# A change to a kernel

A Trainium2 kernel in raw Bass. Each change is traced through the code before it is run; then its result is given, and at the end why.

## The inputs

The reference program's inputs, by name, type and shape:

~~~text
L0_attn_x: float32 [8, 512, 128]
L0_attn_norm_w: float32 [128]
L0_attn_in_proj_w: float32 [772, 128]
L0_attn_conv_w: float32 [256, 1, 4]
L0_attn_conv_b: float32 [256]
L0_attn_A_log: float32 [4]
L0_attn_D: float32 [4]
L0_attn_dt_bias: float32 [4]
L0_attn_out_proj_w: float32 [128, 256]
L0_ffn_Wg: float32 [8, 128]
L0_ffn_W1: float32 [8, 512, 128]
L0_ffn_b1: float32 [8, 512]
L0_ffn_Wo: float32 [128, 256]
L0_ffn_bo: float32 [128]
L1_attn_ln_w: float32 [128]
L1_attn_ln_b: float32 [128]
L1_attn_Wh: float32 [128, 512]
L1_attn_bh: float32 [512]
L1_attn_Wqk: float32 [128, 128]
L1_attn_bqk: float32 [128]
L1_attn_qk_w: float32 [4, 128]
L1_attn_qk_b: float32 [4, 128]
L1_attn_rel_table: float32 [32]
L1_attn_Wout: float32 [256, 128]
L1_attn_bout: float32 [128]
L1_ffn_w_gate: int32 [384, 128]
L1_ffn_w_up: int32 [384, 128]
L1_ffn_w_down: int32 [128, 384]
~~~

## The kernel

This version passes the check below. Parts that the changes do not touch are left out, as marked.

~~~python
import concourse.bass as bass
from concourse import mybir
from contextlib import ExitStack
ALU = mybir.AluOpType
ACT = mybir.ActivationFunctionType
AX = mybir.AxisListType
F32 = mybir.dt.float32
F32R = mybir.dt.float32r
BF16 = mybir.dt.bfloat16
I32 = mybir.dt.int32
U32 = mybir.dt.uint32
P = 128
SEQS, TOK = 8, 512
CH = TOK // P
NT = SEQS * CH
# ... lines 16 to 37 left out
def build(nc, x_in, vectors, rows, in_wT, W1T, b1, squares, W4, b4, Wff, out):
    ctx = ExitStack()
    with ctx:
        def sb(name, shape, dt=F32):
            return ctx.enter_context(nc.sbuf_tensor(name, shape, dt))
        def sem(name):
            return ctx.enter_context(nc.semaphore(name))
        X = sb("X", [P, SEQS, CH, P])
        RES = sb("RES", [P, SEQS, CH, P])
        res_shift = sb("res_shift", [P, SEQS, CH])
        res_rstd = sb("res_rstd", [P, SEQS, CH])
        ps = ctx.enter_context(nc.psum_tensor("ps", [P, 8, 512], F32))
        def bank(b):
            return ps[:, b, :]
# ... lines 52 to 55 left out
        earlier = sb("earlier", [P, P], BF16)
# ... lines 57 to 80 left out
        bo_rows, bout_rows = shared[:, 40:168], shared[:, 168:296]
        out_weights = sb("out_weights", [P, 6, P])
        w_out, w_o, w_att = (out_weights[:, 2 * k:2 * k + 2] for k in range(3))
# ... lines 84 to 96 left out
        add = sb("add", [P, CH, P])
        z_cols, near, before = w_in[:, 0:TOK], w_in[:, TOK:TOK + P], w_in[:, TOK + P:TOK + 2 * P]
# ... lines 99 to 124 left out
        both = sb("both", [P, SEQS, CH])
# ... lines 126 to 143 left out
        NC = NT * HEADS
        dt_t, ecum_t, etail_t, dec_t = (sb(n, [P, SEQS, CH, HEADS]) for n in ("dt_t", "ecum_t", "etail_t", "dec_t"))
        expA = sb("expA", [P, HEADS])
        parts = sb("parts", [P, NT, P], BF16)
# ... lines 148 to 187 left out
        accT = sb("accT", [P, 2, 2, P])
# ... lines 189 to 193 left out
        at = sb("at", [P, 2, TOK])
# ... lines 195 to 199 left out
        x_loaded, w1_loaded, weights_loaded, rel_written, rel_loaded = (
            sem(n) for n in ("x_loaded", "w1_loaded", "weights_loaded", "rel_written", "rel_loaded"))
        consts, fillers = sem("consts"), sem("fillers")
        set_v, set_t, set_a, set_g = sem("set_v"), sem("set_t"), sem("set_a"), sem("set_g")
        parts_written, rows_moved, out_stored = sem("parts_written"), sem("rows_moved"), sem("out_stored")
        x_new, stats_made, mv_made, scale_made, z_made = (
# ... lines 206 to 213 stand in the diff
        expA_made, cum_in_psum, cum_copied, parts_made, partsT_in_psum, shifted_made, wlo_made, resD_made = (
            sem(n) for n in ("expA_made", "cum_in_psum", "cum_copied", "parts_made", "partsT_in_psum", "shifted_made",
                             "wlo_made", "resD_made"))
        xs_made, ladd_made, x_final = sem("xs_made"), sem("ladd_made"), sem("x_final")
        taps_made, conv2_made = sem("A_taps"), sem("A_conv2")
        early_loaded, resA_made = sem("early_loaded"), sem("resA_made")
        proj_made, tap_made, conv_made, bc_made, th_made, xc_made, tz_made, gz_made = (
            sem("A_" + n) for n in ("proj", "tap", "conv", "bc", "th", "xc", "tz", "gz"))
        G_made, T_made, D_made, E_made, M_made, dtx_made, btok_made, wdtx_made = (
            sem("A_" + n) for n in ("G", "T", "D", "E", "M", "dtx", "btok", "wdtx"))
        Y_made, y1_made, y_made, S_made, sd_made, st_made, YT_made, yf_made, yg_made, out_made = (
            sem("A_" + n) for n in ("Y", "y1", "y", "S", "sd", "st", "YT", "yf", "yg", "out"))
        logits_made, lg_read, gate_v, gate_a, pick_made, rank_made, rk_read, dest_made, z_cols_made, below_made, z_cols_T = (
            sem("G_" + n) for n in ("logits", "lg", "gate_v", "gate_a", "pick", "rank", "rk", "dest", "z_cols", "below", "z_cols_T"))
        table_v, table_made, back_made, cleared = sem("table_v"), sem("table_made"), sem("back_made"), [sem(f"cleared{g}") for g in range(2)]
        scattered = [sem(f"scattered{k}") for k in range(4)]
        slot_loaded = [sem(f"slot_loaded{k}") for k in range(AHEAD)]
        slot_stored = [sem(f"slot_stored{k}") for k in range(4)]
        zvar_made, zpow_made, rvar_made, rpow_made, ln_step = (
            sem(n) for n in ("zvar", "zpow", "rvar", "rpow", "ln_step"))
        slotT_made, slot_hi, slot_lo, h_made, tanh_made, g_made = (
            sem("S_" + n) for n in ("slotT", "hi", "lo", "h", "tanh", "g"))
        gathered = [sem(f"gathered{k}") for k in range(CH)]
        acc_made, accT_in_psum, accT_made, moe_made = (sem("B_" + n) for n in ("acc", "accTp", "accT", "moe"))
        cproj_made, cact_made, var_made, s1_made, s2_made, lkT_made, lkt_made, att_made = (
            sem("C_" + n) for n in ("proj", "act", "var", "s1", "s2", "lkT", "lkt", "att"))
        kv_made, kvs_made, o_made, og_made, cout_made, cz_made, czb_made = (
            sem("C_" + n) for n in ("kv", "kvs", "o", "og", "out", "cz", "czb"))
        gu_made, sg_made, hf_made, dn_made = (
            sem("D_" + n) for n in ("gu", "sg", "hf", "dn"))
        block = ctx.enter_context(nc.Block())
        def cols(c):
            return slice(c * P, (c + 1) * P)
# ... lines 247 to 266 left out
        def quad_loads(n):
            return 16 * sum(len(quad_tiles(*QUADS[m])) for m in range(n % AHEAD, n + 1, AHEAD))
# ... lines 269 to 276 left out
        def gseqs(g):
            return slice(g * SPLIT, SPLIT + g * (SEQS - SPLIT))
        def gate_at(step):
            return [(i, step - CH * (i + 1)) for i in range(SEQS)]
        def z_ring(stage, i):
            return {0: 0, 1: i % 4, 2: i % 2, 3: 0}[stage]
        SCATTER_AT = {14: ((0, 0),), 15: ((0, 1),), 16: ((0, 2),), 18: ((0, 3), (1, 0)), 19: ((1, 1),), 20: ((1, 2),),
                      22: ((1, 3), (2, 0)), 23: ((2, 1),), 24: ((2, 2),), 26: ((2, 3), (3, 0)), 27: ((3, 1),),
# ... lines 285 to 293 stand in the diff
        @block.sync
# ... lines 295 to 379 left out
        def _(pool):
# ... lines 381 to 395 left out
            def scales(i, done):
                pool.wait_ge(mv_made, (i + 1) * CH)
                pool.wait_ge(scale_made, i)
                pool.wait_ge(xs_made, i)
                m, v = mv[:, :, 0], mv[:, :, 1]
                pool.tensor_scalar(negmean[:], m, -1.0, None, ALU.mult).then_inc(pool_step, 1)
                pool.tensor_scalar(vars_t[:, 0], v, LN_EPS, None, ALU.add).then_inc(pool_step, 1)
                pool.tensor_scalar(vars_t[:, 1], v, 1.0 + RMS_EPS, LN_EPS * RMS_EPS, ALU.mult, ALU.add)\
                    .then_inc(pool_step, 1)
                pool.wait_ge(pool_step, done + 3)
                pool.wait_ge(z_made, i * CH)
                pool.tensor_tensor(rstds[:], vars_t[:], mhalf[:], ALU.pow).then_inc(pool_step, 1)
                pool.wait_ge(pool_step, done + 4)
                pool.tensor_tensor(shift[:], negmean[:], rstds[:, 1], ALU.mult).then_inc(scale_made, 1)
                pool.tensor_copy(x_rstd[:, i, :], rstds[:, 0]).then_inc(xs_made, 1)
                return done + 4
# ... lines 412 to 429 left out
            def gather(t):
                i, c = divmod(t, CH)
                if t in (0, SPLIT * CH):
                    pool.wait_ge(back_made, group(i) + 1)
                    for k in range(4):
                        pool.wait_ge(slot_stored[k], 16 * (PAIRS // 4) * (group(i) + 1))
                if t >= CH:
                    pool.wait_ge(acc_made, t - CH + 1)
                for k in range(2):
                    pool.indirect_dma_start(got[:, c, k], None, g_rows[group(i)],
                                            bass.IndirectOffsetOnAxis(ap=back[:, i, k, c:c + 1], axis=0))\
                        .then_inc(gathered[c], 16)
            def gate(step, place):
# ... lines 443 to 449 stand in the diff
                        scatter(i, c)
            done = scales(0, 0)
# ... lines 452 to 454 left out
            for i in range(1, SEQS):
                done = scales(i, done)
# ... lines 457 to 495 left out
            def convA(i, k):
                if k == 1:
                    pool.wait_ge(tap_made, i * 2 + 2)
                else:
                    pool.wait_ge(conv2_made, i * 3 + k - 1)
                pool.wait_ge(taps_made, i * 3 + k)
                pool.tensor_tensor(u[:, 1, k:], u[:, 1, k:], taps[k - 1][:, 0:TOK - k], ALU.add).then_inc(conv2_made, 1)
            def stepA(i, c, par, first=False, last=False):
                gate(i * CH + c, 0)
# ... lines 505 to 511 left out
                elif c == CH - 1 and not last:
                    decayedA(i + 1, 0)
                if c == 1 and not last:
                    convA(i + 1, 1)
                if not (first and c == 0):
                    gateA(i * CH + c - 1, (c + 3) % CH, par if c > 0 else 1 - par)
                if c == 1 and not last:
                    convA(i + 1, 2)
                    convA(i + 1, 3)
                gate(i * CH + c, 1)
            def gateA(t, c, par):
                pool.wait_ge(yf_made, 2 * t + 2)
                pool.tensor_tensor(yf[:, c % 2], yf[:, c % 2], gz[par][:, :, cols(c)], ALU.mult).then_inc(yg_made, 1)
# ... lines 525 to 527 left out
            for k in range(1, 4):
                convA(0, k)
# ... lines 530 to 539 left out
            gateA(NT - 1, CH - 1, 1)
            for step in range(NT, GATE_END):
                gate(step, 0)
                gate(step, 1)
# ... lines 544 to 557 stand in the diff
                if i + 4 < SEQS:
                    gather((i + 4) * CH)
                    gather((i + 4) * CH + 1)
                power(2 + j // SEQS, j % SEQS)
                if i + 4 < SEQS:
                    gather((i + 4) * CH + 2)
                    gather((i + 4) * CH + 3)
# ... lines 565 to 590 left out
        def _(act):
# ... lines 592 to 596 left out
            def z(stage, i, tiles=range(CH)):
                n = stage * SEQS + i
                if tiles[0] == 0:
                    act.wait_ge(scale_made, n + 1)
                    if stage == 1:
                        act.wait_ge(zT_made, SEQS)
                        if i > 3:
                            act.wait_ge(z_cols_T, i - 3)
                            act.wait_ge(scattered[i % 4], 2 * CH * 16)
                    elif stage == 2 and i < 2:
                        act.wait_ge(z_cols_T, SEQS)
                        act.wait_ge(scattered[i], 2 * CH * 16 * 2)
                    else:
                        act.wait_ge(zT_made, HI_AT[stage] + (i - 1 if stage == 2 else i))
                dst = Zr[z_ring(stage, i)]
                k = 1 if stage in (0, 2) else 0
                for c in tiles:
                    act.activation(dst[:, c], X[:, i, c], ACT.Identity, bias=shift[:, c:c + 1],
                                   scale=rstds[:, k, c:c + 1]).then_inc(z_made, 1)
            def input_z(i, c, made):
                act.activation(z1[:, c], X[:, i, c], ACT.Identity, bias=x_shift[:, i, c:c + 1],
# ... lines 618 to 625 stand in the diff
                        act.activation(z_cols, bank(7), ACT.Copy).then_inc(z_cols_made, 1)
            act.wait_ge(early_loaded, 16 * NEARLY)
# ... lines 628 to 672 left out
            def tanhA(i, half, par, free):
                act.wait_ge((conv_made, conv2_made)[half], i * 3 + 3)
                if free is not None:
                    act.wait_ge(yf_made, free)
                act.activation(xc[par][:, half], u[:, half], ACT.Tanh).then_inc(th_made, 1)
            def bcA(i, n, par):
# ... lines 679 to 682 left out
                elif not isinstance(i, int) or i > 0:
# ... lines 684 to 697 left out
                act.wait_ge(Y_made, i * CH + max(c - 1, 0))
                act.activation(Edec[:, c % 2].rearrange("p h i -> p (h i)"), bank(4), ACT.Exp).then_inc(E_made, 1)
# ... lines 700 to 705 stand in the diff
                    if not first:
                        act.wait_ge(YT_made, i * CH - 1)
# ... lines 708 to 712 left out
                if not last:
                    if c < 2:
                        tapA(i + 1, c)
# ... lines 716 to 723 stand in the diff
            def stageA(i, par, first=False, last=False):
                for c in range(CH):
                    stepA(i, c, par, first, last)
            for half in range(2):
                tanhA(0, half, 0, None)
# ... lines 729 to 749 left out
            def accT_copy(t, b):
                act.wait_ge(accT_in_psum, t + 1)
                if t > 1:
                    act.wait_ge(moe_made, t - 1)
                act.activation(accT[:, t % 2], bank(b)[:, 0:HID].rearrange("p (k n) -> p k n", k=2), ACT.Copy)\
# ... lines 755 to 759 left out
            for n, (g, q) in enumerate(QUADS):
# ... lines 761 to 774 stand in the diff
            def siluC(i, par, n):
# ... lines 776 to 779 left out
                elif n in (1, 4):
# ... lines 781 to 797 left out
            def stageC(i, par, last=False):
# ... lines 799 to 825 left out
                act.wait_ge(resC_made, i)
# ... lines 827 to 839 left out
            def residD(i):
                act.wait_ge(dn_made, i + 1)
                act.activation(RES[:, i].rearrange("p c d -> p (c d)"), bank(7), ACT.Copy).then_inc(resD_made, 1)
# ... lines 843 to 860 left out
        def _(dve):
# ... lines 862 to 865 left out
            def stats(stage, i):
                bn_stats(stage, i)
                bn_aggr(stage, i)
            def scales(stage, i):
                n = stage * SEQS + i
                dve.wait_ge(zpow_made, n - SEQS + 1)
                dve.wait_ge(z_made, n * CH)
                k = 1 if stage == 2 else 0
                if stage == 3:
                    dve.scalar_tensor_tensor(shift[:], mv[:, :, 0], -1.0, rstds[:, k], ALU.mult, ALU.mult)\
                       .then_inc(scale_made, 1)
                else:
                    ln_op(dve.scalar_tensor_tensor(prod[:], mv[:, :, 0], -1.0, rstds[:, k], ALU.mult, ALU.mult))
                    dve.wait_ge(ln_step, steps_ln[0])
                    dve.tensor_scalar(shift[:], prod[:], 1.0, None, ALU.add).then_inc(scale_made, 1)
                if stage == 2:
                    dve.tensor_copy(x_rstd[:, i], rstds[:, 0]).then_inc(xs_made, 1)
                    dve.scalar_tensor_tensor(x_shift[:, i], mv[:, :, 0], -1.0, rstds[:, 0], ALU.mult, ALU.mult)\
                       .then_inc(xs_made, 1)
            def bn_stats(stage, i):
                n = stage * SEQS + i
                dve.wait_ge(mv_made, n * CH)
                if stage > 0:
                    dve.wait_ge(x_new, n - SEQS + 1)
                for c in range(CH):
                    dve.bn_stats(stats_t[:, c], X[:, i, c]).then_inc(stats_made, 1)
            def bn_aggr(stage, i):
                n = stage * SEQS + i
                dve.wait_ge(stats_made, (n + 1) * CH)
                dve.wait_ge(scale_made, n)
                for c in range(CH):
                    dve.bn_aggr(mv[:, c], stats_t[:, c]).then_inc(mv_made, 1)
                if stage > 0:
                    dve.wait_ge(mv_made, (n + 1) * CH)
                    dve.wait_ge(zpow_made, n - SEQS)
                    ins = dve.tensor_scalar(vars_t[:, 0], mv[:, :, 1], LN_EPS, None, ALU.add)
                    if stage == 2:
                        ins = dve.tensor_scalar(vars_t[:, 1], mv[:, :, 1], 1.0 + LN_EPS, LN_EPS * LN_EPS, ALU.mult, ALU.add)
                    ins.then_inc(zvar_made, 1)
            def x_add(stage, i):
                n = RES_AT[stage, i]
                dve.wait_ge(rpow_made, n + 1)
                if stage == 2:
                    ln_op(dve.tensor_tensor(res_rstd[:, i], rtemp[:, 0], weight[:, i], ALU.mult))
                    dve.wait_ge(ln_step, steps_ln[0])
                for c in range(CH):
                    ins = dve.scalar_tensor_tensor(X[:, i, c], RES[:, i, c], res_rstd[:, i, c:c + 1], X[:, i, c],
                                                   ALU.mult, ALU.add)
                ins.then_inc(x_new, 1)
                constant(stage, i)
# ... lines 916 to 928 left out
            def rstats(stage, i):
                rbn_stats(stage, i)
                rbn_aggr(stage, i)
            def rbn_stats(stage, i):
                n = RES_AT[stage, i]
                dve.wait_ge(rmv_made, n * CH)
                if stage == 1:
                    dve.wait_ge(resA_made, (i + 1) * CH)
                elif stage == 2:
                    dve.wait_ge(resB_made, i + 1)
                elif stage == 3:
                    dve.wait_ge(resC_made, i + 1)
                else:
                    dve.wait_ge(resD_made, i + 1)
                for c in range(CH):
                    dve.bn_stats(rstats_t[:, c], RES[:, i, c]).then_inc(rstats_made, 1)
            def rbn_aggr(stage, i):
                n = RES_AT[stage, i]
                dve.wait_ge(rstats_made, (n + 1) * CH)
                dve.wait_ge(rpow_made, n)
                for c in range(CH):
                    dve.bn_aggr(rmv[:, c], rstats_t[:, c]).then_inc(rmv_made, 1)
                dve.wait_ge(rmv_made, (n + 1) * CH)
                ln_op(dve.tensor_copy(means[:, stage - 1, i], rmv[:, :, 0]))
                if stage == 2:
                    ln_op(dve.tensor_tensor(wsquare[:, i], weight[:, i], weight[:, i], ALU.mult))
                    dve.wait_ge(ln_step, steps_ln[0])
                    ln_op(dve.tensor_tensor(wsquare[:, i], wsquare[:, i], rmv[:, :, 1], ALU.mult))
                    dve.wait_ge(ln_step, steps_ln[0])
                    dve.tensor_scalar(rvar[:], wsquare[:, i], LN_EPS, None, ALU.add).then_inc(rvar_made, 1)
                else:
                    dve.tensor_scalar(rvar[:], rmv[:, :, 1], LN_EPS, None, ALU.add).then_inc(rvar_made, 1)
# ... lines 961 to 964 left out
            def gate_logits(i, step):
                dve.wait_ge(YT_made, min(step, NT))
                dve.wait_ge(out_made, min(step - 1, NT))
# ... lines 968 to 1011 left out
            def gate_rows(i, step):
                dve.wait_ge(YT_made, min(step, NT))
                dve.wait_ge(out_made, min(step - 1, NT))
                dve.wait_ge(rank_made, i + 1)
                if i + 1 in (SPLIT, SEQS):
                    dve.tensor_copy(tb[:, 0], bank(2)[:, 3 * P + CH * EXPERTS:3 * P + (CH + 1) * EXPERTS]).then_inc(table_v, 1)
                dve.tensor_tensor(rowbase[:], bank(2)[:, 3 * P:3 * P + CH * EXPERTS].rearrange("p (c e) -> p c e", c=CH),
                                  regions[:, group(i)].unsqueeze(1).to_broadcast([P, CH, EXPERTS]), ALU.add)\
                   .then_inc(rk_read, 1)
            def gate_dests(i):
                dve.wait_ge(rk_read, i + 1)
# ... lines 1023 to 1027 left out
            def slot_table(g):
# ... lines 1029 to 1070 left out
                dve.tensor_tensor(back[:, seqs].rearrange("p s k c -> p (s k c)"),
                                  dest[:, seqs].rearrange("p s k c -> p (s k c)"), right[:, 0:many], ALU.add)\
# ... lines 1073 to 1087 stand in the diff
                    if place == 2 and at == 1:
# ... lines 1089 to 1094 stand in the diff
            stats(0, 0)
            dve.wait_ge(early_loaded, 16 * NEARLY)
            dve.tensor_scalar(w_in[:], w_in[:], normw[:], None, ALU.mult).then_inc(set_v, 1)
            stats(0, 1)
# ... lines 1099 to 1102 left out
            def stage0(i, par, first=False, last=False):
                if not last:
                    if par == 0:
                        dve.wait_ge(x_loaded, (i + 4) * 8)
                    stats(0, i + 2)
# ... lines 1108 to 1119 left out
            def other_weights():
# ... lines 1121 to 1128 left out
                for k in sorted(set(BUCKETS[16:])):
                    first, many = BUCKETS.index(k), BUCKETS.count(k)
# ... lines 1131 to 1137 left out
            cb = lambda a: a.unsqueeze(1).to_broadcast([P, NT, HEADS])
# ... lines 1139 to 1141 left out
            def step(ins):
# ... lines 1143 to 1147 left out
            step(dve.tensor_tensor(th3(sm[:, 0]), dt_raw[:, :, 0], cb(dtb[:]), ALU.add))
            step(dve.tensor_tensor(th3(sm[:, 0]), th3(sm[:, 0]), dt_raw[:, :, 1], ALU.add))
            dve.wait_ge(step_a, 2)
            step(dve.tensor_scalar(sm[:, 5], sm[:, 2], 2.0, None, ALU.add))
            step(dve.reciprocal(sm[:, 6], sm[:, 5]))
            step(dve.tensor_tensor(sm[:, 7], sm[:, 2], sm[:, 6], ALU.mult))
            step(dve.tensor_tensor(sm[:, 5], sm[:, 7], sm[:, 7], ALU.mult))
            step(dve.tensor_scalar(sm[:, 6], sm[:, 5], 1.0 / 15, None, ALU.mult))
# ... lines 1156 to 1163 left out
            def convA(i, k):
                if k == 1:
                    dve.wait_ge(tap_made, i * 2 + 1)
                else:
                    dve.wait_ge(conv_made, i * 3 + k - 1)
                dve.scalar_tensor_tensor(u[:, 0, k:], bank(0)[:, 0:TOK - k], convw[:, 0, 3 - k:4 - k],
                                         u[:, 0, k:], ALU.mult, ALU.add).then_inc(conv_made, 1)
# ... lines 1171 to 1199 left out
            def xcA(i, par, half):
                dve.wait_ge(th_made, i * 2 + half + 1)
                dve.scalar_tensor_tensor(xc[par][:, half], xc[par][:, half], 1.0, u[:, half], ALU.add, ALU.mult)\
                   .then_inc(xc_made, 1)
# ... lines 1204 to 1217 left out
            def decayed(i, c):
                dve.wait_ge(E_made, i * CH + c + 1)
                dve.wait_ge(G_made, i + 1)
                dve.tensor_tensor(Mdec[:, c % 2], Edec[:, c % 2],
                                  bank(5)[:, cols(c)].unsqueeze(1).to_broadcast([P, HEADS, P]), ALU.mult)\
                   .then_inc(M_made, 1)
            def residA(t, i, c):
                dve.wait_ge(out_made, t + 1)
                dve.wait_ge(YT_made, min(t + 2, NT))
                dve.wait_ge(xs_made, i + 1)
                dve.scalar_tensor_tensor(RES[:, i, c], X[:, i, c], x_rstd[:, i, c:c + 1], bank(2)[:, 2 * P:3 * P],
                                         ALU.mult, ALU.add).then_inc(resA_made, 1)
            def yfA(t, c, par, ring):
# ... lines 1231 to 1233 left out
                for half in range(2):
                    dve.scalar_tensor_tensor(yf[:, c % 2, half], xc[par][:, half, cols(c)], dskip[:, half:half + 1],
                                             bank(2)[:, cols(half)], ALU.mult, ALU.add).then_inc(yf_made, 1)
            def stepA(i, c, par, first=False, last=False):
# ... lines 1238 to 1241 left out
                if c > 0:
# ... lines 1243 to 1247 left out
                    if c < CH - 1:
                        dve.wait_ge(S_made, i * 3 + c + 1)
                        dve.wait_ge(sd_made, i * 2 + c)
# ... lines 1251 to 1258 stand in the diff
                gate(t, 1)
                if not (first and c < 2):
                    residA(t - 2, i if c >= 2 else i - 1, (c + 2) % CH)
# ... lines 1262 to 1270 stand in the diff
                    gzA(i + 1, 1 - par, 1)
                gate(t, 2)
# ... lines 1273 to 1275 left out
            convA(0, 3)
            xcA(0, 0, 0)
            xcA(0, 0, 1)
# ... lines 1279 to 1299 left out
            def combine(t):
                i, c = divmod(t, CH)
                dve.wait_ge(gathered[c], 32 * (i + 1))
                if t >= CH:
# ... lines 1304 to 1309 stand in the diff
                    ins = dve.scalar_tensor_tensor(RES[:, i, c], bo_rows[:], both[:, i, c:c + 1], bank(b)[:, cols(c)],
                                                   ALU.mult, ALU.add)
                ins.then_inc(resB_made, 1)
            slot_rest(0)
            residA(NT - 2, SEQS - 1, CH - 2)
            yfA(NT - 1, CH - 1, 1, True)
            slot_gate(0)
# ... lines 1317 to 1325 stand in the diff
                        expert_weights(g)
                    if GFIRST[g] + j > 0:
                        slot_gate(GFIRST[g] + j)
                    if j % 4 == 1 and n + 1 < len(QUADS):
# ... lines 1330 to 1353 stand in the diff
                if not isinstance(i, int) or i > 0:
# ... lines 1355 to 1358 left out
            def residC(i):
                dve.wait_ge(czb_made, i + 1)
                dve.wait_ge(cout_made, i + 1)
                dve.tensor_tensor(RES[:, i], z1[:], bank(5).rearrange("p (c d) -> p c d", c=CH), ALU.add)\
                   .then_inc(resC_made, 1)
# ... lines 1364 to 1367 left out
            def stageC(i, par, last=False):
# ... lines 1369 to 1373 left out
                quad = at[:, 0].rearrange("p (c i) -> p c i", c=CH)
                lin = at[:, 1].rearrange("p (c i) -> p c i", c=CH)
# ... lines 1376 to 1387 left out
                dve.scalar_tensor_tensor(at[:, 0], at[:, 0], 0.0, at[:, 0], ALU.max, ALU.mult).then_inc(att_made, 1)
# ... lines 1389 to 1391 left out
                dve.tensor_tensor(at[:, 0], at[:, 0], at[:, 1], ALU.add).then_inc(att_made, 1)
                j = i + 2
                x_add(2 + j // SEQS, j % SEQS)
                stats(2 + j // SEQS, j % SEQS)
# ... lines 1396 to 1399 left out
                scales(2 + j // SEQS, j % SEQS)
                if moe:
                    residB(i + 3, 4)
                    rstats(2, i + 3)
                if i > 0:
                    rstats(3, i - 1)
# ... lines 1406 to 1419 left out
            x_add(3, 2)
            stats(3, 2)
            residC(SEQS - 1)
            rstats(3, SEQS - 1)
            scales(3, 2)
            def lastD(i):
# ... lines 1426 to 1429 left out
                for c in range(CH):
                    dve.tensor_scalar(last_add[:, c], RES[:, i, c], res_rstd[:, i, c:c + 1], res_shift[:, i, c:c + 1],
                                      ALU.mult, ALU.add).then_inc(ladd_made, 1)
            def stageD(i, par, first=0, last=0):
                for m in range(3):
                    if m == 0 and first < 2 and last < 1:
                        x_add(3, i + 2)
# ... lines 1437 to 1440 left out
                    if m == 0 and first < 2 and last < 1:
                        stats(3, i + 2)
                if first < 2 and last < 2:
                    lo(3, i + 1, ZT_lo[1 - par][:], ZT_hi[1 - par][:])
                if first < 2 and last < 1:
                    scales(3, i + 2)
                if first < 1:
                    lastD(i - 2)
                if first < 2:
                    rstats(4, i - 1)
            for i in range(SEQS):
                stageD(i, i % 2, first=max(2 - i, 0), last=max(i - SEQS + 3, 0) if i > SEQS - 3 else 0)
            rstats(4, SEQS - 1)
# ... lines 1454 to 1459 left out
        def _(pe):
# ... lines 1461 to 1465 left out
            def zT(stage, i, free=None, value=0):
# ... lines 1467 to 1470 left out
                for c in range(CH):
                    ins = pe.transpose(bank(5)[:, cols(c)], Zr[z_ring(stage, i)][:, c], ident[:])
# ... lines 1473 to 1484 stand in the diff
                        pe.wait_ge(pick_made, i + 1)
# ... lines 1486 to 1502 left out
                    if place == 1 and at == 8:
                        pe.wait_ge(z_cols_made, i + 1)
                        pe.wait_ge(rk_read, i)
                        for c in range(CH):
                            ins = pe.matmul(bank(2)[:, 3 * P + c * EXPERTS:3 * P + (c + 1) * EXPERTS], z_cols[:, cols(c)],
                                            wg[:], start=True, stop=True, skip_group_check=True)
                        ins.then_inc(logits_made, 1)
                    if place == 0 and at == 7:
                        pe.wait_ge(z_made, (SEQS + i + 1) * CH)
                        pe.wait_ge(st_made, 3 * min(step // CH + 1, SEQS))
                        pe.wait_ge(z_cols_made, i)
                        for c in range(CH):
                            ins = pe.transpose(bank(7)[:, cols(c)], Zr[i % 4][:, c], ident[:])
                        ins.then_inc(z_cols_T, 1)
            def zt(par, c=None):
                part = slice(0, TOK) if c is None else cols(c)
                return ZT_hi[par][:, part], ZT_lo[par][:, part]
            pe.wait_ge(consts, 5)
            def stage0(i, par):
# ... lines 1522 to 1529 left out
                for c in range(CH):
                    dst = bank(2)[:, 0:2 * NC].rearrange("p (s c r) -> p s c r", s=SEQS, c=CH)[:, i, c]
                    zh, zl = XT_hi[:, i, cols(c)], XT_lo[:, i, cols(c)]
# ... lines 1533 to 1557 left out
            def chunk_in(i, c, par):
# ... lines 1559 to 1563 left out
                for half in range(2):
                    ins = pe.transpose(bank(3)[:, cols(half)], xc[par][:, half, cols(c)], ident[:])
                if c < CH - 1:
                    ins = pe.transpose(bank(3)[:, INNER:INNER + P], Bf[:, cols(c)], ident[:])
# ... lines 1568 to 1571 left out
                for h in range(HEADS):
                    ins = pe.matmul(bank(4)[:, cols(h)], headrows[:, h, :], parts[:, t, :], start=False,
                                    stop=h == HEADS - 1)
                ins.then_inc(D_made, 1)
            def pairsA(i, par):
                pe.wait_ge(bc_made, i * 2 + 2)
                pe.wait_ge(M_made, i * CH)
                for c in range(CH):
                    ins = pe.matmul(bank(5)[:, cols(c)], Bf[:, cols(c)], Cf[par][:, cols(c)], start=True, stop=True)
                ins.then_inc(G_made, 1)
            def outA(t, c):
                pe.wait_ge(yg_made, t + 1)
# ... lines 1584 to 1589 stand in the diff
                pe.wait_ge(y_made, t + 1)
                pe.wait_ge(yf_made, 2 * t)
                for half in range(2):
                    ins = pe.transpose(bank(2)[:, cols(half)], ytok[:, c % 2, cols(half)], ident[:])
                ins.then_inc(YT_made, 1)
            def stepA(i, c, par, first=False, last=False):
# ... lines 1596 to 1598 left out
                gate(t, 0)
# ... lines 1600 to 1604 left out
                if c > 0:
                    pe.wait_ge(st_made, i * 3 + c)
                    ins = pe.matmul(bank(6)[:, INNER:2 * INNER], Cf[par][:, cols(c)], St, start=True, stop=True)
# ... lines 1608 to 1617 left out
                if not last:
                    for k in ((0,), (1,), (2, 3, 4), (5,))[c]:
# ... lines 1620 to 1626 stand in the diff
                    yT_A(t - 1, (c + 3) % CH)
            def stageA(i, par, first=False, last=False):
# ... lines 1629 to 1656 left out
            def slot_T(n):
# ... lines 1658 to 1660 left out
                if n == 0:
                    pe.wait_ge(E_made, NT)
                tiles = quad_tiles(g, q)
                for j in tiles:
                    ins = pe.transpose(bank(4)[:, cols(j % 4)], slot_z[n % AHEAD][:, j % 4], ident[:])
                ins.then_inc(slotT_made, 1)
            def slot_h(n, quad, j, expert):
                if n == 0:
                    pe.wait_ge(gz_made, 2 * SEQS)
                elif n == 2:
                    pe.wait_ge(dtx_made, NT)
                    pe.wait_ge(btok_made, 3 * SEQS)
                elif n == 3:
                    pe.wait_ge(M_made, NT)
                elif n > 3:
# ... lines 1676 to 1682 left out
            def accT_B(t, b):
# ... lines 1684 to 1686 left out
                for h in range(2):
                    ins = pe.transpose(bank(b)[:, cols(h)], acc[:, t % CH, cols(h)], ident[:])
                ins.then_inc(accT_in_psum, 1)
            def moe_out(t, b):
                pe.wait_ge(accT_made, t + 1)
# ... lines 1692 to 1701 stand in the diff
                tiles = quad_tiles(g, q)
                if q == 0:
                    pe.wait_ge(table_made, g + 1)
                _, experts = nc.values_load_multi_w_load_instructions(
# ... lines 1706 to 1714 stand in the diff
                        yT_A(NT - 1, CH - 1)
                    if g == 0 and j == 1:
                        pe.wait_ge(resA_made, NT - 1)
                        outA(NT - 1, CH - 1)
# ... lines 1719 to 1725 stand in the diff
                return w4_hi[:, a:b], w4_lo[:, a:b]
            def projC(i, par, n):
                pe.wait_ge(lo_made, 1 + (SEQS + i))
                if n == 0:
                    pe.wait_ge(lkt_made, i)
                    ins = split3(bank(2), w4p(512, 640), zt(par))
                elif n in (1, 4):
                    pe.wait_ge(cact_made, i * 5)
                    if n == 1 and i > 0:
                        pe.wait_ge(resB_made, min(i + 3, SEQS))
                    if n == 4:
                        pe.wait_ge(kvs_made, i * 3)
                    k = 1 if n == 1 else 0
                    for c in range(2):
                        ins = split3(bank(3 + k)[:, c * HID:(c + 1) * HID], zt(par, 2 * k + c), w4p(0, HID))
# ... lines 1741 to 1751 left out
            def outC(i, left):
                pe.wait_ge(og_made, i * 2 + 2)
                pe.wait_ge(lo_made, left)
                for c in range(CH):
                    for half in range(2):
                        ins = pe.matmul(bank(5)[:, cols(c)], og[:, half, cols(c)], w_att[:, half],
# ... lines 1758 to 1764 left out
            def stageC(i, par, last=False):
# ... lines 1766 to 1771 left out
                    pe.wait_ge(accT_made, 3 * CH)
                for c in range(CH):
                    ins = pe.matmul(bank(6)[:, cols(c)], q[:, 2, cols(c)], q[:, 0, cols(c)], start=True, stop=True)
                ins.then_inc(s1_made, 1)
                if i == 0:
                    pe.wait_ge(resB_made, 3)
                for c in range(CH):
                    ins = pe.matmul(bank(7)[:, cols(c)], q[:, 3, cols(c)], q[:, 1, cols(c)], start=True, stop=True)
                ins.then_inc(s2_made, 1)
                for c in range(CH):
                    ins = pe.transpose(bank(2)[:, cols(c)], q[:, 3, cols(c)], ident[:])
                ins.then_inc(lkT_made, 1)
                pe.wait_ge(cact_made, i * 5 + 5)
                zT(2 + (i + 1) // SEQS, (i + 1) % SEQS, resC_made, max(i - 1, 0))
# ... lines 1786 to 1792 left out
                if moe:
                    moe_out(t, 4)
# ... lines 1795 to 1801 left out
                if moe:
                    moe_out(t + 1, 4)
                    accT_B(t + 3, 1)
                    moe_out(t + 2, 4)
# ... lines 1806 to 1810 left out
                if moe:
                    moe_out(t + 3, 4)
# ... lines 1813 to 1816 left out
                for half in range(2):
                    for c in range(CH):
                        dst = bank(6 + half)[:, cols(c)]
                        ins = pe.matmul(dst, vt[par][:, c, cols(half)], at[:, 0, cols(c)], start=True, stop=c == 0)
                        if c > 0:
                            ins = pe.matmul(dst, kvs[:, c - 1, cols(half)], q[:, 1, cols(c)], start=False, stop=True)
# ... lines 1823 to 1831 left out
            zT(3, 1, resC_made, SEQS - 1)
# ... lines 1833 to 1835 left out
            def down(i, par, tiles):
# ... lines 1837 to 1839 left out
                for c in tiles:
                    for m in range(3):
                        ins = pe.matmul(bank(7)[:, cols(c)], hf[par][:, m, cols(c)], wdn[:, m], start=m == 0, stop=m == 2)
# ... lines 1843 to 1902 left out
~~~

## The check

Each version is built for the chip and then run in the instruction-level simulator with its race detector on. The run must end, and the outputs must be finite and agree with the reference within bounds. A version can fail by a data race, a semaphore race, a deadlock, NaN or inf, wrong values, a read of memory that it has not written, or a refusal by the build. The simulator fills memory that was never written with NaN and refuses most reads of bytes that still belong to an earlier tile. The race detector takes semaphore waits and drains, with what follows from them, as order. Queue order serves between TensorE's matmuls and transposes, except in the row-tile case below; on another engine it does not order a compute instruction's write after an earlier compute instruction's read, whatever the distance. It also counts as data races, when nothing orders them, two engines on one PSUM bank and 32-partition quadrant, reads included; two matmuls from different row tiles of one tiling mode into one bank and quadrant; and two Pool instructions in which different Q7 cores both read or both write the same 16 partitions, the cores being counted from each operand's start partition. A wait on an engine's compute instruction covers its earlier compute instructions. Most reads of SBUF or PSUM bytes last written under another tensor's name are refused, padding included.

## Change 1, to the kernel above

~~~diff
--- before.py
+++ after.py
@@ -206,8 +206,8 @@
             sem(n) for n in ("x_new", "stats_made", "mv_made", "scale_made", "z_made"))
         zT_made, hi_made, lo_made = sem("zT_made"), sem("hi_made"), sem("lo_made")
         pool_step = sem("pool_step")
-        resB_made, resC_made, rstats_made, rmv_made = (
-            sem(n) for n in ("resB_made", "resC_made", "rstats_made", "rmv_made"))
+        resB_made, resB_tile, resC_made, rstats_made, rmv_made = (
+            sem(n) for n in ("resB_made", "resB_tile", "resC_made", "rstats_made", "rmv_made"))
         fold_made, folded, w1hi_made, w1lo_made, dt_made = (
             sem(n) for n in ("fold_made", "folded", "w1hi_made", "w1lo_made", "dt_made"))
         step_v, step_a = sem("step_v"), sem("step_a")
@@ -285,9 +285,9 @@
                       28: ((3, 2), (3, 3)), 30: ((4, 0),), 31: ((4, 1),), 32: ((4, 2), (4, 3)),
                       34: tuple((5, c) for c in range(CH)), 38: tuple((6, c) for c in range(CH)),
                       42: tuple((7, c) for c in range(CH))}
-        STRIDE = 3
         GATE_END = CH * SEQS + 12
         H_BANKS = (0, 1, 3, 5)
+        MOE_BANKS = (7, 2)
         GATE_BANKS, UP_BANKS = (0, 4, 3), (1, 2, 6)
         EARLY_D = 2
         MOE_AT = tuple(range(12, 36, 2))
@@ -443,7 +443,7 @@
                 for i, at in gate_at(step):
                     if place == 0 and at == 2:
                         res_power(1, i)
-                    if place == 0 and at == 3:
+                    if place == 0 and at == 4:
                         power(1, i)
                 if place == 1:
                     for i, c in SCATTER_AT.get(step, ()):
@@ -544,14 +544,15 @@
             for t in range(2 * CH + 1):
                 gather(t)
             res_power(2, 0)
-            gather(2 * CH + 1)
+            for t in range(2 * CH + 1, 3 * CH):
+                gather(t)
             power(2, 0)
-            for t in range(2 * CH + 2, 3 * CH):
-                gather(t)
+            gather(3 * CH)
+            gather(3 * CH + 1)
             res_power(2, 1)
+            gather(3 * CH + 2)
+            gather(3 * CH + 3)
             power(2, 1)
-            for t in range(3 * CH, 4 * CH):
-                gather(t)
             res_power(2, 2)
             def stageC(i):
                 j = i + 2
@@ -618,8 +619,8 @@
                                scale=x_rstd[:, i, c:c + 1]).then_inc(made, 1)
             def gate(step, place):
                 for i, at in gate_at(step):
-                    if place == 0 and at in (4, 5):
-                        z(1, i, range(2 * at - 8, 2 * at - 6))
+                    if place == 0 and at in (5, 6):
+                        z(1, i, range(2 * at - 10, 2 * at - 8))
                     if place == 0 and at == 7:
                         act.wait_ge(z_cols_T, i + 1)
                         act.wait_ge(logits_made, i)
@@ -700,6 +701,8 @@
             def stepA(i, c, par, first=False, last=False):
                 if c < CH - 1:
                     decayA(i, c + 1)
+                if c == 2 and not last:
+                    tanhA(i + 1, 0, 1 - par, i * CH * 2)
                 gate(i * CH + c, 0)
                 if c == 0:
                     act.wait_ge(Y_made, i * CH + 1)
@@ -716,8 +719,8 @@
                     if c == 2:
                         bcA(i + 1, 0, 1 - par)
                         bcA(i + 1, 1, 1 - par)
-                    if c in (1, 2):
-                        tanhA(i + 1, c - 1, 1 - par, i * CH * 2)
+                    if c == 2:
+                        tanhA(i + 1, 1, 1 - par, i * CH * 2)
                     if c == 3:
                         tzA(i + 1, 0, 1 - par, i * CH)
                         tzA(i + 1, 1, 1 - par, i * CH)
@@ -761,14 +764,14 @@
                 for j in quad_tiles(g, q):
                     if j == 4:
                         weights_exp(g)
-                    if g == 0 and j % STRIDE == 2 and NT + j // STRIDE < GATE_END:
-                        gate(NT + j // STRIDE, 0)
+                    if g == 0 and 0 < j and j % 2 == 0 and NT + j // 2 - 1 < GATE_END:
+                        gate(NT + j // 2 - 1, 0)
                     slot_tanh(GFIRST[g] + j)
                     if j % 4 == 1 and n + 1 < len(QUADS):
                         slot_halves(n + 1)
                     if g == 1 and j - 2 in MOE_AT:
                         accT_copy(MOE_AT.index(j - 2), 6)
-                    if g == 1 and j == 31:
+                    if g == 1 and j == 32:
                         z(2, 0)
             hi(2, 0, ZT_hi[0][:], h_made, quad_end(len(QUADS) - 2))
             z(2, 1)
@@ -1073,15 +1076,14 @@
                    .then_inc(back_made, 1)
             def gate(step, place):
                 for i, at in gate_at(step):
-                    if place == 1 and at == 3:
+                    if place == 1 and at == 4:
                         scales(1, i)
                     if place == 1 and at == 8:
                         gate_logits(i, step)
-                    if place == 1 and at == 9:
-                        gate_rows(i, step)
                     if place == 2 and at == 8:
                         gate_picks(i)
                     if place == 2 and at == 9:
+                        gate_rows(i, step)
                         gate_dests(i)
                     if place == 2 and at == 10 and i + 1 in (SPLIT, SEQS):
                         slot_table(group(i))
@@ -1089,6 +1091,7 @@
                         rstats(1, i)
                     if place == 2 and at == 2:
                         x_add(1, i)
+                    if place == 2 and at == 3:
                         stats(1, i)
             dve.memset(credit[:, 1:2], 0.0).then_inc(hf_made, DCREDIT)
             dve.wait_ge(x_loaded, 16)
@@ -1251,8 +1254,6 @@
                         dve.tensor_tensor(St, Sd, bank(7)[:, 0:INNER], ALU.add).then_inc(st_made, 1)
                     dve.wait_ge(y1_made, i * 3 + c)
                     dve.tensor_tensor(ytok[:, c % 2], ytok[:, c % 2], bank(6)[:, 0:INNER], ALU.add).then_inc(y_made, 1)
-                if c == 2 and not last:
-                    xcA(i + 1, 1 - par, 0)
                 if c == CH - 1 and not last:
                     chunk_in(i + 1, 0)
                     decayed(i + 1, 0)
@@ -1262,9 +1263,12 @@
                 if not (first and c == 0):
                     yfA(t - 1, (c + 3) % CH, par if c > 0 else 1 - par, not (first and c < 3))
                 if c == 0 and not last:
-                    for k in range(1, 4):
-                        convA(i + 1, k)
+                    convA(i + 1, 1)
+                if c == 1 and not last:
+                    convA(i + 1, 2)
+                    convA(i + 1, 3)
                 if c == 2 and not last:
+                    xcA(i + 1, 1 - par, 0)
                     xcA(i + 1, 1 - par, 1)
                 if c == CH - 1 and not last:
                     gzA(i + 1, 1 - par, 0)
@@ -1304,6 +1308,15 @@
                     dve.wait_ge(accT_in_psum, t - CH + 1)
                 dve.scalar_tensor_tensor(acc[:, c], got[:, c, 1], second[:, i, c:c + 1], got[:, c, 0],
                                          ALU.mult, ALU.add).then_inc(acc_made, 1)
+            def residB_tile(t):
+                i, c = divmod(t, CH)
+                dve.wait_ge(moe_made, t + 1)
+                ins = dve.scalar_tensor_tensor(RES[:, i, c], bo_rows[:], both[:, i, c:c + 1], bank(MOE_BANKS[t % 2])[:, 0:P],
+                                               ALU.mult, ALU.add)
+                ins.then_inc(resB_tile, 1)
+                if c == CH - 1:
+                    dve.wait_ge(resB_tile, t + 1)
+                    dve.sem_inc(resB_made, 1)
             def residB(i, b):
                 dve.wait_ge(moe_made, (i + 1) * CH)
                 for c in range(CH):
@@ -1317,9 +1330,12 @@
             residA(NT - 1, SEQS - 1, CH - 1)
             for n, (g, q) in enumerate(QUADS):
                 for j in quad_tiles(g, q):
-                    if g == 0 and j % STRIDE == 2 and NT + j // STRIDE < GATE_END:
-                        for place in range(3):
-                            gate(NT + j // STRIDE, place)
+                    if g == 0 and 0 < j and NT + j // 2 - 1 < GATE_END:
+                        if j % 2 == 0:
+                            gate(NT + j // 2 - 1, 0)
+                            gate(NT + j // 2 - 1, 1)
+                        elif j > 2:
+                            gate(NT + j // 2 - 1, 2)
                     if j == 3:
                         below_top(g)
                     if j == 6:
@@ -1330,24 +1346,22 @@
                         slot_rest(n + 1)
                     if g == 1 and j in MOE_AT:
                         combine(MOE_AT.index(j))
-                    if g == 1 and j == 24:
-                        residB(0, 7)
-                        rstats(2, 0)
-                    if g == 1 and j == 27:
-                        x_add(2, 0)
-                        stats(2, 0)
-                    if g == 1 and j == 30:
-                        scales(2, 0)
-                    if g == 1 and j == 32:
-                        residB(1, 7)
-                        rstats(2, 1)
-                    if g == 1 and j == 35:
-                        x_add(2, 1)
-                        stats(2, 1)
-                    if g == 1 and j == 38:
-                        scales(2, 1)
+                    if g == 1 and j - 5 in MOE_AT:
+                        residB_tile(MOE_AT.index(j - 5))
+                    if g == 1 and j in (24, 32):
+                        rbn_stats(2, (j - 24) // 8)
+                    if g == 1 and j in (25, 33):
+                        rbn_aggr(2, (j - 25) // 8)
+                    if g == 1 and j in (27, 35):
+                        x_add(2, (j - 27) // 8)
+                    if g == 1 and j in (28, 36):
+                        bn_stats(2, (j - 28) // 8)
+                    if g == 1 and j in (29, 37):
+                        bn_aggr(2, (j - 29) // 8)
+                    if g == 1 and j in (30, 38):
+                        scales(2, (j - 30) // 8)
             lo(2, 0, ZT_lo[0][:], ZT_hi[0][:])
-            residB(2, 7)
+            residB_tile(3 * CH - 1)
             rstats(2, 2)
             def variants(i, par):
                 dve.wait_ge(cact_made, i * 5 + 1)
@@ -1473,12 +1487,12 @@
                 ins.then_inc(zT_made, 1)
             def gate(step, place):
                 for i, at in gate_at(step):
-                    if place == 1 and at in (8, 9):
+                    if place == at - 7 and at in (8, 9):
                         if step < NT:
                             pe.wait_ge(yf_made, 2 * (step - 1))
                         else:
                             pe.wait_ge(resA_made, NT)
-                    if place == 1 and at == 9:
+                    if place == 2 and at == 9:
                         last = i + 1 in (SPLIT, SEQS)
                         rank = bank(2)[:, 3 * P:3 * P + CH * EXPERTS]
                         total = bank(2)[:, 3 * P + CH * EXPERTS:3 * P + (CH + 1) * EXPERTS]
@@ -1584,6 +1598,8 @@
                 for half in range(2):
                     ins = pe.matmul(bank(2)[:, 2 * P:3 * P], yf[:, c % 2, half], w_out[:, half], start=half == 0, stop=half == 1)
                 ins.then_inc(out_made, 1)
+            def ranks(step):
+                return sum(1 for i in range(SEQS) if CH * (i + 1) + 9 < step)
             def z_copies(step):
                 return sum(1 for i in range(SEQS) if CH * (i + 1) + 7 < step)
             def yT_A(t, c):
@@ -1620,7 +1636,9 @@
                         projA(i + 1, k)
                 if t > 1:
                     pe.wait_ge(yf_made, 2 * (t - 1))
+                pe.wait_ge(rk_read, ranks(t))
                 gate(t, 1)
+                gate(t, 2)
                 if not (first and c < 2):
                     outA(t - 2, (c + 2) % CH)
                 if not (first and c == 0):
@@ -1692,10 +1710,13 @@
                 if t == 0:
                     pe.wait_ge(resA_made, NT)
                     pe.wait_ge(rk_read, SEQS)
-                if t % CH == 0:
+                if 1 < t < 3 * CH:
+                    pe.wait_ge(resB_tile, t - 1)
+                if t >= 3 * CH and t % CH == 0:
                     pe.wait_ge(resB_made, t // CH)
+                at = 0 if t < 3 * CH else t % CH
                 for h in range(2):
-                    ins = pe.matmul(bank(b)[:, cols(t % CH)], accT[:, t % 2, h], w_o[:, h], start=h == 0, stop=h == 1)
+                    ins = pe.matmul(bank(b)[:, cols(at)], accT[:, t % 2, h], w_o[:, h], start=h == 0, stop=h == 1)
                 ins.then_inc(moe_made, 1)
             slot_T(0)
             for n, (g, q) in enumerate(QUADS):
@@ -1706,9 +1727,12 @@
                     tile_expert[0:1, g, tiles[0]:tiles[0] + len(tiles)], engines=[mybir.EngineType.PE], min_val=0,
                     max_val=512 * (EXPERTS - 1), skip_runtime_bounds_check_because=IN_RANGE)
                 for j in tiles:
-                    if g == 0 and j % STRIDE == 2 and NT + j // STRIDE < GATE_END:
-                        gate(NT + j // STRIDE, 0)
-                        gate(NT + j // STRIDE, 1)
+                    if g == 0 and 0 < j and NT + j // 2 - 1 < GATE_END:
+                        if j % 2 == 0:
+                            gate(NT + j // 2 - 1, 0)
+                            gate(NT + j // 2 - 1, 1)
+                        elif j > 2:
+                            gate(NT + j // 2 - 1, 2)
                     slot_h(GFIRST[g] + j, n, j, experts[j - 4 * q])
                     if g == 0 and j == 0:
                         outA(NT - 2, CH - 2)
@@ -1719,7 +1743,7 @@
                     if j % 4 == 1 and n + 1 < len(QUADS):
                         slot_T(n + 1)
                     if g == 1 and j - 4 in MOE_AT:
-                        moe_out(MOE_AT.index(j - 4), 7)
+                        moe_out(MOE_AT.index(j - 4), MOE_BANKS[MOE_AT.index(j - 4) % 2])
                     if g == 1 and j - 2 in MOE_AT:
                         accT_B(MOE_AT.index(j - 2), 6)
             def w4p(a, b):
~~~

### Trace

1. The hunks, in order.
 - A semaphore `resB_tile` is added.
 - `STRIDE` goes and `MOE_BANKS = (7, 2)` comes.
 - Pool `power(1, i)` moves from `at == 3` to 4, and the Pool gathers are reordered around `res_power`/`power(2, ...)`.
 - ACT `z(1, i)` moves from `at` 4,5 to 5,6. Both `tanhA` calls for sequence i+1 go to c == 2.
 - ACT gates in the slot loop fall on even j, and `z(2, 0)` moves to j == 32.
 - DVE `scales(1, i)` moves to `at` 4, `gate_rows` to place 2, and `stats(1, i)` to `at` 3.
 - DVE `convA` is split over c = 0 and 1, and `xcA` half 0 moves later.
 - `residB_tile` reads one 128-column tile from bank 7 or bank 2.
 - The DVE slot loop spreads stage 2's statistics over several j.
 - PE ranks move to place 2 with a `rk_read` wait, and `moe_out` writes `bank(b)[:, 0:P]` for t < 12 with waits on `resB_tile`.

2. Stage 1's normalisation chain, for sequence i at step CH*(i+1)+at:
 - at 2: Pool `res_power`, DVE `x_add`
 - at 3: DVE `stats`
 - at 4: Pool `power` at place 0, DVE `scales` at place 1
 - at 5,6: ACT `z(1, i, range(0, 2))` and `range(2, 4)`
 - at 7: PE transposes after `z_made >= (SEQS + i + 1) * CH`

 Every producer still precedes its consumer. The first range has `tiles[0] == 0`, so the guard block still runs. The next sequence is four steps later, and `scales` waits for `z_made` n*CH before it overwrites `shift`. This closes.

3. Ranks and `gate_rows`. Could PE and DVE deadlock? In step t PE runs `gate(t, 2)`, then `outA(t-2)` and `yT_A(t-1)`. DVE `gate_rows(i, t)` waits `YT_made >= t` and `out_made >= t-1`, which are exactly those two calls, and they stand after the rank in PE order.

 `ranks(t)` counts `CH*(i+1)+9 < t`, so at t = 14 it is 1 (i = 0, step 13). It asks only for a `gate_rows` of an earlier step. That DVE place 2 needs nothing from PE step 14. The cycle does not exist.

4. The tail gates. In group 0, j = 2 gives step 32 at places 0 and 1, j = 3 gives step 32 at place 2, and j = 24, 25 give step 43, below `GATE_END` = 44. PE and DVE use the same formula, and ACT takes place 0 on even j. The old constants covered the same 12 steps at j = 2, 5, ..., 35. `elif j > 2` drops j = 1, where j//2-1 would be -1. The counts agree.

5. The convolution. `convA(i+1, 1)` runs at c = 0, and k = 2, 3 at c = 1. `tanhA(i+1, 0)` at c = 2 waits `conv_made >= (i+1)*3+3`, met by DVE's step c = 1. `xcA` follows both at c = 2 with waits on `th_made`. The ACT order is half 0, then half 1, which matches `i * 2 + half + 1`. The waits before later `projA` writes are left out; the printed lines show no cycle.

6. The Pool order, against the DVE loop. `gather(t)` waits `acc_made >= t-3`.
 - `gather(8)` needs `combine(4)` (j = 20), then `res_power(2, 0)` serves `x_add` at j = 27.
 - `gather(11)` needs `combine(7)` (j = 26), then `power(2, 0)` serves `scales` at j = 30.
 - `gather(13)` needs `combine(9)` (j = 30), then `res_power(2, 1)` serves `x_add` at j = 35.
 - `gather(15)` needs `combine(11)` (j = 34), then `power(2, 1)` serves `scales` at j = 38.

 Each gather's requirement stands before the DVE instruction that needs the power behind it. There is no deadlock.

7. The MOE pipeline, for tile t: `combine` at j = 12+2t, `accT_B` and `accT_copy` at 14+2t, `moe_out` at 16+2t, `residB_tile` at 17+2t. `moe_out(t)` for 1 < t < 12 waits `resB_tile >= t-1`, so `residB_tile(t-2)`, the last reader of that bank, is done at j = 13+2t.

 First trips: t = 0 uses bank 7 and t = 1 uses bank 2. `moe_out(0)` waits `resA_made >= NT` and `rk_read >= SEQS`, which cover DVE's earlier bank 2 reads, `yfA` and the `tb` copy included. t = 3 (j = 23) raises `resB_made` to 1 after `wait_ge(resB_tile, 4)`, before `rbn_stats(2, 0)` at j = 24. These close.

8. Last trip: t = 11. 39 = 5 + 34 would put `residB_tile(11)` at j = 39 in the loop, and the diff also calls it after the loop. The tile count of group 1 is left out; the call after the loop stands either way.

 That call reads `bank(MOE_BANKS[11 % 2])`, which is bank 2, columns 0 to 127, all 128 partitions. The old `residB(2, 7)` read bank 7. Who writes bank 2 next?

9. PE's next write of bank 2 is `projC(0, 0, 0)`:
 `pe.wait_ge(lo_made, 1 + (SEQS + i))`
 `pe.wait_ge(lkt_made, i)`
 `ins = split3(bank(2), w4p(512, 640), zt(par))`

 For i = 0 the second wait is for 0. The first is for 9, one increment per `lo`, whose ninth is stage 2's sequence 0: the operand `zt(par)` is what `lo(2, 0, ZT_lo[0][:], ZT_hi[0][:])` completes.

 The DVE order is `lo(2, 0, ...)`, then `residB_tile(3 * CH - 1)`. So the wait covers DVE only up to `lo`. It does not cover the `scalar_tensor_tensor` that reads bank 2 just behind it.

10. Is there another wait that orders them? `stageC` has `if i == 0: pe.wait_ge(resB_made, 3)`, but it stands directly before the `bank(7)` matmuls of `s2_made`. It protected the old bank. `s1` and `s2` consume `q`, which comes from the projections, so `projC(0)` is earlier on the PE queue.

 In `projC`, `resB_made` is waited for only with `n == 1 and i > 0`. DVE's `variants(0)` waits `cact_made >= 1`, downstream of the projection, so its work cannot be an indirect guard for it.

 PE's own `moe_out(11)` precedes `projC` in queue order, but that orders writer against writer, not against DVE's read. `residB_tile(11)` waits only for `moe_made >= 12` and nothing of `projC`. Neither direction is ordered. Parts of `stageC` and the lines before it are left out; no printed line there supplies the guard, and the old code needed none for bank 2 after `rk_read` and `resA_made`.

11. The consequence. PE writes bank 2 over all its columns while DVE may read columns 0 to 127 of the same bank and quadrants. The Trainium skill's PSUM page says that two engines on one bank and quadrant at once raise a collision and that the hardware does not arbitrate. Even apart from timing, the detector sees an unordered write and read of the same bytes.

12. Remaining: bank 7's last reader is `residB_tile(10)`, covered by `resB_made >= 3` before `s2`. Tiles t >= 12 keep bank 4, `t % CH` columns and the `resB_made` wait. `sem_inc(resB_made)` and the later `.then_inc` are both on DVE, in sequence.

13. Weighing. The gate, convolution and gather moves close. The only fault found is the move of the last odd MOE tile into bank 2 without moving the guard ahead of `projC(0)`. It is unordered on every schedule. The forecast is a data race in PSUM bank 2 between `residB_tile(11)` on DVE and `projC(0, 0, 0)` on PE.

Verdict before the run: it fails with a data race (chance of passing: 14 in 100).

### Result

The version failed with a data race.

~~~text
PsumBankConflict: PSUM bank conflict (core 0): PE WRITE(ps) and the earlier DVE READ(ps) both use PSUM bank 2, partitions 0-31, and nothing orders them: the earlier instruction is DVE instruction #992 and engine PE is only synchronized with DVE instructions through #991.
Prior Instruction I-5286 : DVE TensorScalarPtr wait:S[B_moe]>=12 out=[dt.float32@RES_set+1408:[[4096, 128], [1, 128]]] in=[dt.float32@shared_set+40:[[296, 128], [1, 128]], dt.float32@both_set+11:[[32, 128], [1, 1]], dt.float32@ps_set+1024:[[4096, 128], [1, 128]]] op0=AluOpType.mult reverse0=False op1=AluOpType.add reverse1=False apply_transpose=False is_tensor_scalar_addr=False is_scalar_tensor_tensor=True is_tensor_tensor_scan=False negate_second_output=False  update:S[resB_tile]++1
Current Instruction I-9303 :  PE Matmult wait:S[C_lkt]>=0 out=[dt.float32@ps_set+1024:[[4096, 128], [1, 512]]] in=[dt.float32r@ZT_hi0_set:[[512, 128], [1, 512]], dt.float32r@w4_hi_set+512:[[640, 128], [1, 128]]] start_tensor_calc=True stop_tensor_calc=False tile_size=(128, 128) tile_position=(0, 0) 
~~~

## Trying a fix

Steps 9 and 10 found it. The prior instruction, DVE #992 with B_moe>=12 and both_set+11, is residB_tile(11). The current Matmult, with C_lkt>=0, is projC(0, 0, 0). PE knows DVE only through #991. The repair is a resB_tile wait for 12 before that write.

~~~diff
--- before.py
+++ after.py
@@ -1753,4 +1753,6 @@
                 if n == 0:
                     pe.wait_ge(lkt_made, i)
+                    if i == 0:
+                        pe.wait_ge(resB_tile, 3 * CH)
                     ins = split3(bank(2), w4p(512, 640), zt(par))
                 elif n in (1, 4):
~~~

The twelfth resB_tile increment belongs to the read of bank 2, so the write follows it. A deadlock is unlikely: residB_tile(11) needs moe_out(11), issued at j = 38 ahead of projC, and lo(2, 0), already awaited. Bank 7 keeps its resB_made wait before s2. The count assumes that group 1 likely ends at j = 38. What remains is a later fault, hidden so far in left-out lines. Chance of passing: 85 in 100.

The patched version passed the check.

The pass confirms that waiting for the twelfth `resB_tile` increment cures the fault; the patched version was not run on a chip. It gives up only the overlap of `projC(0, 0, 0)` with that last read. Moving `residB_tile(3 * CH - 1)` ahead of `lo(2, 0, ...)` is another place to mend, not run. That group 1 ends at j = 38 was a guess at left-out lines; the pass agrees with it.

## Why change 1 failed

The check's text gives the rule: PE and DVE on one PSUM bank and quadrant must be ordered, whichever comes first. Before the change `residB(2, 7)` read bank 7, which `pe.wait_ge(resB_made, 3)` ahead of the `s2_made` matmuls protected.

A chip could be harmed too: the Trainium skill's PSUM page says that the hardware neither arbitrates nor stalls, and that colliding readers mostly get wrong data. Not run on a chip.

The trace in hindsight. The forecast of a data race was right. Steps 8 to 10 decided it. Step 9's count of `lo_made` and step 10's place of `projC(0)` ahead of the `s2_made` wait rested partly on left-out lines; the message and the pass settle both as far as this pair needs. Step 8's open tile count for group 1 did not matter to the verdict. Steps 2 to 6 closed moves that the patched version keeps unchanged, and it passed the check.

To carry over. When an accumulator tile is moved to another PSUM bank, find the next access to that bank by another engine in the same quadrants, and check that waits, direct or through other engines, order it after the completion of the last read there. A guard placed before the old bank's next writer may come too late for the new one.
